# A change to a kernel

A Trainium2 kernel in Tile for eight cores. Each change is traced through the code before it is run; then its result is given, and at the end why.

## The inputs

From the reference program:

~~~python
kernel_name = 'mk_audio_tower_d1_tok_aud1d1024_r4_793f22'
~~~

The reference program's inputs, by name, type and shape, before any split over the cores:

~~~text
x: bfloat16 [16, 4000]
L0_tok_W_h: bfloat16 [512, 32]
L0_tok_b_h: bfloat16 [512]
L0_tok_W_o: bfloat16 [256, 512]
L0_tok_b_o: bfloat16 [256]
L0_tok_W_r: bfloat16 [256, 32]
L0_tok_b_r: bfloat16 [256]
L0_attn_W_dq: bfloat16 [256, 64]
L0_attn_W_uq: bfloat16 [64, 256]
L0_attn_W_dkv: bfloat16 [256, 64]
L0_attn_W_uk: bfloat16 [64, 256]
L0_attn_W_uv: bfloat16 [64, 256]
L0_attn_W_o: bfloat16 [256, 256]
L0_ffn_router_w: bfloat16 [256, 8]
L0_ffn_router_b: bfloat16 [8]
L0_ffn_w1: bfloat16 [8, 256, 1024]
L0_ffn_b1: bfloat16 [8, 1024]
L0_ffn_w2: bfloat16 [8, 1024, 256]
L0_ffn_b2: bfloat16 [8, 256]
~~~

## The kernel

This version passes the check below.

~~~python
import concourse.bass as bass
import concourse.tile as tile
from concourse import mybir
from concourse.replica_groups import get_cc_xor_peer_info
BF = mybir.dt.bfloat16
F32 = mybir.dt.float32
F16 = mybir.dt.float16
I32 = mybir.dt.int32
U32 = mybir.dt.uint32
U16 = mybir.dt.uint16
ACT = mybir.ActivationFunctionType
ALU = mybir.AluOpType
AX = mybir.AxisListType
ENG = mybir.EngineType
MESH = ("core_a", "core_b", "hbm")
NEG = -1.0e30
T = 125
def input_shard_spec():
    return {"x": (MESH, None)}
def kernel(tc, ins, outs):
    nc = tc.nc
    out = outs[0][:, :, :]
    W = {k.replace("L0_", ""): v[tuple(slice(None) for _ in v.shape)] for k, v in ins.items()}
    def after(later, earlier):
        tc.add_manual_dep(later.ins, earlier.ins.name,
                          mybir.DependencyInfo(mybir.DependencyClass.NoSync, mybir.DependencyReason.DATA),
                          reason="issue order")
        return later
    with tc.tile_pool(name="const", bufs=1) as cp, \
            tc.tile_pool(name="work", bufs=2) as wp, \
            tc.tile_pool(name="hid", bufs=4) as hp, \
            tc.tile_pool(name="big", bufs=2) as bp, \
            tc.tile_pool(name="ps", bufs=8, space=bass.MemoryType.PSUM) as pp:
        pid = nc.partition_id()
        xin = cp.tile([T, 4, 16], BF, name="xin")
        nc.sync.dma_start(out=xin[:], in_=W["x"].flatten().rearrange("(t p f) -> p t f", t=4, p=T))
        wh_n = cp.tile([128, 4, 32], BF, name="wh_n")
        nc.scalar.dma_start(out=wh_n[:], in_=W["tok_W_h"].rearrange("(i p) f -> p i f", p=128))
        whT = cp.tile([34, 512], BF, name="whT")
        nc.sync.dma_start(out=whT[32:33, :], in_=W["tok_b_h"].unsqueeze(0))
        wo_n = cp.tile([128, 2, 512], BF, name="wo_n")
        nc.scalar.dma_start(out=wo_n[:], in_=W["tok_W_o"].rearrange("(i p) f -> p i f", p=128))
        wr_n = cp.tile([128, 2, 32], BF, name="wr_n")
        nc.sync.dma_start(out=wr_n[:], in_=W["tok_W_r"].rearrange("(i p) f -> p i f", p=128))
        wrT = cp.tile([34, 256], BF, name="wrT")
        nc.sync.dma_start(out=wrT[32:33, :], in_=W["tok_b_o"].unsqueeze(0))
        nc.sync.dma_start(out=wrT[33:34, :], in_=W["tok_b_r"].unsqueeze(0))
        wd = cp.tile([128, 2, 128], BF, name="wd")
        nc.sync.dma_start(out=wd[:, :, 0:64], in_=W["attn_W_dq"].rearrange("(c p) f -> p c f", p=128))
        nc.sync.dma_start(out=wd[:, :, 64:128], in_=W["attn_W_dkv"].rearrange("(c p) f -> p c f", p=128))
        wu = cp.tile([128, 256], BF, name="wu")
        nc.sync.dma_start(out=wu[0:64, :], in_=W["attn_W_uq"])
        nc.sync.dma_start(out=wu[64:128, :], in_=W["attn_W_uk"])
        wv = cp.tile([128, 256], BF, name="wv")
        nc.sync.dma_start(out=wv[64:128, :], in_=W["attn_W_uv"])
        wo2 = cp.tile([128, 4, 256], BF, name="wo2")
        wo_src = W["attn_W_o"].rearrange("(g j d) f -> j d g f", g=4, j=4)
        wo2_fill = nc.vector.memset(wo2[:], 0.0)
        for j in range(4):
            nc.sync.dma_start(out=wo2[32 * j:32 * j + 16, :, :], in_=wo_src[j])
        rw = cp.tile([128, 2, 8], BF, name="rw")
        nc.sync.dma_start(out=rw[:], in_=W["ffn_router_w"].rearrange("(c p) f -> p c f", p=128))
        rb = cp.tile([128, 8], BF, name="rb")
        nc.sync.dma_start(out=rb[:], in_=W["ffn_router_b"].partition_broadcast(128))
        b1n = cp.tile([8, 1024], BF, name="b1n")
        nc.sync.dma_start(out=b1n[:], in_=W["ffn_b1"])
        b2r = cp.tile([128, 8, 256], BF, name="b2r")
        nc.sync.dma_start(out=b2r[:].rearrange("p e f -> p (e f)"), in_=W["ffn_b2"].flatten().partition_broadcast(128))
        w1 = cp.tile([128, 8, 2, 1024], BF, name="w1")
        w2 = cp.tile([128, 8, 8, 256], BF, name="w2")
        for e in range(8):
            nc.sync.dma_start(out=w1[:, e], in_=W["ffn_w1"][e].rearrange("(c p) f -> p c f", p=128))
            nc.sync.dma_start(out=w2[:, e], in_=W["ffn_w2"][e].rearrange("(c p) f -> p c f", p=128))
        filler = cp.tile([128, 500], BF, name="filler")
        nc.vector.memset(filler[:], 0.0)
        ident = cp.tile([128, 128], BF, name="ident")
        nc.gpsimd.memset(ident[:], 1.0)
        nc.gpsimd.affine_select(out=ident[:], in_=ident[:], pattern=[[-1, 128]], compare_op=ALU.is_equal,
                                fill=0.0, base=0, channel_multiplier=1)
        xcT = cp.tile([34, 500], BF, name="xcT")
        after(wo2_fill, nc.vector.memset(xcT[:], 1.0))
        maskS = cp.tile([T, T], BF, name="maskS")
        nc.vector.memset(maskS[:], 0.0)
        nc.gpsimd.affine_select(out=maskS[:], in_=maskS[:], pattern=[[-1, T]], compare_op=ALU.is_ge,
                                fill=NEG, base=0, channel_multiplier=1)
        maskT = cp.tile([T, T], BF, name="maskT")
        nc.vector.memset(maskT[:], 0.0)
        last_select = nc.gpsimd.affine_select(out=maskT[:], in_=maskT[:], pattern=[[1, T]], compare_op=ALU.is_ge,
                                              fill=NEG, base=0, channel_multiplier=-1)
        onecol = cp.tile([128, 4, 32], F32, name="onecol_src")
        nc.vector.memset(onecol[:], 0.0)
        nc.vector.memset(onecol[:, :, 16:17], 1.0)
        ones32 = cp.tile([T, 32], BF, name="ones32")
        nc.vector.memset(ones32[:], 1.0)
        epsc = cp.tile([128, 1], F32, name="epsc")
        nc.vector.memset(epsc[:], 1e-5)
        wuq = cp.tile([128, 4, 4, 32], BF, name="wuq")
        mpad = cp.tile([T, 4, 4, 128], BF, name="mpad")
        vpad = cp.tile([T, 4, 16, 32], BF, name="vpad")
        for t_ in (wuq, mpad, vpad):
            after(nc.gpsimd.memset(t_[:], 0.0), last_select)
        indic = cp.tile([128, 1], F32, name="indic")
        indb = cp.tile([128, 128], BF, name="indb")
        nc.vector.tensor_mul(indb[:], ident[:], onecol[:].rearrange("p a b -> p (a b)"))
        nc.vector.tensor_reduce(out=indic[:], in_=indb[:], axis=AX.X, op=ALU.add)
        def warm(n):
            fbank = bank([128, 512])
            for _ in range(n):
                nc.tensor.matmul(fbank[:, 0:500], lhsT=filler[:, 0:128], rhs=filler[:], start=True, stop=True)
        def bank(shape, dt=F32):
            return pp.tile(shape, dt, name="bank_b" if dt == BF else "bank_f", tag="bank")
        table_silu = nc.scalar.preload_act_table_set("silu_and_others")
        with tc.manual_schedule(engines={ENG.PE}):
            warm(7)
            pt = bank([128, 512], BF)
            for i in range(4):
                nc.tensor.transpose(pt[0:32, i * 128:(i + 1) * 128], wh_n[:, i, :], ident[:])
            nc.vector.tensor_copy(whT[0:32, :], pt[0:32, 0:512])
            pt = bank([128, 512], BF)
            for t in range(4):
                nc.tensor.transpose(pt[0:16, t * 128:t * 128 + T], xin[:, t, :], ident[0:T, 0:T])
            nc.vector.tensor_copy(xcT[0:16, :].rearrange("p (t q) -> p t q", t=4),
                                  pt[0:16, :].rearrange("p (t q) -> p t q", t=4)[:, :, 0:T])
            woT = cp.tile([128, 4, 256], BF, name="woT")
            for i in range(2):
                pt = bank([128, 512], BF)
                for c in range(4):
                    nc.tensor.transpose(pt[:, c * 128:(c + 1) * 128], wo_n[:, i, c * 128:(c + 1) * 128], ident[:])
                nc.vector.tensor_copy(woT[:, :, i * 128:(i + 1) * 128], pt[:].rearrange("p (c f) -> p c f", c=4))
            hidT = cp.tile([128, 4, 500], BF, name="hidT")
            for c in range(4):
                ph = bank([128, 512])
                nc.tensor.matmul(ph[:, 0:500], lhsT=whT[0:33, c * 128:(c + 1) * 128], rhs=xcT[0:33, :],
                                 start=True, stop=True)
                silu = after(nc.scalar.activation(hidT[:, c, :], ph[:, 0:500], ACT.Silu), table_silu)
                if c == 0:
                    pt = bank([128, 256], BF)
                    for i in range(2):
                        nc.tensor.transpose(pt[0:32, i * 128:(i + 1) * 128], wr_n[:, i, :], ident[:])
                    nc.vector.tensor_copy(wrT[0:32, :], pt[0:32, 0:256])
            nc.gpsimd.tensor_copy(wuq[:, :, :, 0:16], wu[:].rearrange("p (g j d) -> p g j d", g=4, j=4))
        table_exp = after(nc.scalar.preload_act_table_set("natural_log_exp_and_others"), silu)
        def act(dst, src, func=ACT.Identity, **kw):
            return after(nc.scalar.activation(dst, src, func, **kw), table_exp)
        hs = cp.tile([T, 4, 256], F32, name="hs")
        parts = [cp.tile([T, 2, 256], BF, name=f"part{n}") for n in range(2)]
        xn = cp.tile([T, 4, 256], BF, name="xn")
        x2n = cp.tile([T, 4, 256], BF, name="x2n")
        x2T = cp.tile([128, 500, 2], BF, name="x2T")
        xnT = [cp.tile([128, 2, 250], BF, name=f"xnT{b}") for b in range(2)]
        cT = [cp.tile([128, 250], BF, name=f"cT{b}") for b in range(2)]
        QT = [cp.tile([128, 4, 250], BF, name=f"QT{b}") for b in range(2)]
        KT = [cp.tile([128, 4, 250], BF, name=f"KT{b}") for b in range(2)]
        oTs = [cp.tile([128, 4, 250], BF, name=f"oT{b}") for b in range(2)]
        PTs = [(bp.tile([128, 4, 4, 250], BF, name="big")[0:T], cp.tile([T, 4, 4, T], BF, name=f"PT1_{b}")) for b in range(2)]
        mview = mpad[:].rearrange("p t g (j r) -> p t j g r", r=32)
        def normalise_rows(srcs, dst):
            return scale_rows(srcs, dst, *row_moments(srcs)[0:2])
        def row_moments(srcs):
            n = len(srcs)
            mv = wp.tile([T, 2, 2], F32, name="mv")
            for i, src in enumerate(srcs):
                st = wp.tile([T, 6], F32, name="st")
                nc.vector.bn_stats(st[:], src)
                aggr = nc.vector.bn_aggr(mv[:, i, :], st[:])
            rstd = wp.tile([T, 2], F32, name="rstd")
            act(rstd[:, 0:n], mv[:, 0:n, 1], ACT.Ln, bias=epsc[0:T, :])
            final = act(rstd[:, 0:n], rstd[:, 0:n], ACT.Exp, scale=-0.5)
            return mv, rstd, aggr, final
        def scale_rows(srcs, dst, mv, rstd):
            for i, src in enumerate(srcs):
                last = nc.vector.tensor_scalar(dst[:, i, :], src, mv[:, i, 0:1], rstd[:, i:i + 1], ALU.subtract, ALU.mult)
            return last
        def transpose_rows(src, dstT, n):
            pt = bank([128, 2, n, 128], BF)
            for i in range(n):
                for c in range(2):
                    nc.tensor.transpose(pt[:, c, i, 0:T], src[:, i, c * 128:(c + 1) * 128], ident[0:T, 0:T])
            act(dstT.rearrange("p c (i q) -> p c i q", i=n), pt[:, :, :, 0:T])
        phs = []
        def tokens():
            phs.extend(bank([T, 256]) for _ in range(4))
            def part(c, ts):
                for t in ts:
                    if c < 0:
                        nc.tensor.matmul(phs[t][:], lhsT=xcT[0:34, t * T:(t + 1) * T], rhs=wrT[0:34, :], start=True, stop=False)
                    else:
                        nc.tensor.matmul(phs[t][:], lhsT=hidT[:, c, t * T:(t + 1) * T], rhs=woT[:, c, :], start=False, stop=(c == 3))
            for c, ts in [(-1, range(4))] + [(c, (0, 1)) for c in range(3)] + [(0, (2,)), (3, (0, 1)), (0, (3,))] + [(c, (2, 3)) for c in range(1, 4)]:
                part(c, ts)
            for b in range(2):
                normal = normalise_rows([phs[2 * b + i][:] for i in range(2)], xn[:, 2 * b:2 * b + 2, :])
            return normal
        def keep_tokens(b, behind):
            for t in range(2 * b, 2 * b + 2):
                after(act(hs[:, t, :], phs[t][:]), behind)
            if b == 1:
                nc.gpsimd.tensor_copy(parts[0][:], hs[:, 2:4])
                nc.gpsimd.tensor_sub(parts[1][:], hs[:, 2:4], parts[0][:])
        def project(b):
            transpose_rows(xn[:, 2 * b:2 * b + 2, :], xnT[b][:], 2)
            yield
            pc = bank([128, 250])
            for c in range(2):
                nc.tensor.matmul(pc[:], lhsT=wd[:, c, :], rhs=xnT[b][:, c, :], start=(c == 0), stop=(c == 1))
            keep_tokens(b, act(cT[b][:], pc[:]))
            yield
            for a in range(2):
                pq, pk = bank([128, 512]), bank([128, 512])
                for p_, r in ((pq, slice(0, 64)), (pk, slice(64, 128))):
                    for g in (2 * a, 2 * a + 1):
                        nc.tensor.matmul(p_[:, (g % 2) * 250:(g % 2) * 250 + 250],
                                         lhsT=wuq[r, g].rearrange("p j d -> p (j d)"), rhs=cT[b][r, :],
                                         start=True, stop=True)
                qd, kd = (t_[b][:, 2 * a:2 * a + 2, :].rearrange("p g q -> p (g q)") for t_ in (QT, KT))
                if b == 0:
                    nc.vector.tensor_copy(qd, pq[:, 0:500])
                else:
                    act(qd, pq[:, 0:500])
                act(kd, pk[:, 0:500], bias=indic[:])
                yield
        def values(b):
            for t in range(2 * b, 2 * b + 2):
                pv = bank([T, 256])
                nc.tensor.matmul(pv[:], lhsT=cT[b][64:128, (t % 2) * T:(t % 2 + 1) * T], rhs=wv[64:128, :], start=True, stop=True)
                act(vpad[:, t, :, 0:16], pv[:].rearrange("p (h d) -> p h d", h=16))
        def scores(gs, jp, n, moff, mask, lhs, rhs, ps):
            ps += [bank([T, 512]) for _ in range(2)]
            for jj in range(2):
                dst = ps[jj][:, 0:500].rearrange("p (g k) -> p g k", k=n)
                nc.tensor.matmul(dst[:, :, moff:moff + T], lhsT=ident[0:T, 0:T],
                                 rhs=mask[:].unsqueeze(1).to_broadcast([T, len(gs), T]),
                                 start=True, stop=False, skip_group_check=True)
            yield False
            for gi, g in enumerate(gs):
                for jj in range(2):
                    j = jp * 2 + jj
                    nc.tensor.matmul(ps[jj][:, gi * n:(gi + 1) * n], lhsT=lhs(j, g), rhs=rhs(j, g),
                                     start=False, stop=True, skip_group_check=True)
                if g != gs[-1]:
                    yield False
            ps[:] = [p[:, 0:500].rearrange("p (g k) -> p g k", k=n) for p in ps]
        def units(*gens):
            gens = list(gens)
            while gens:
                gens = [g_ for g_ in gens if not next(g_)]
        A, G01, G23 = [0, 1, 2, 3], [0, 1], [2, 3]
        def max_units(b, jp):
            for qt, gs in ((1, G01), (0, A), (1, G23)) if b == 0 else ((0, A), (1, G01), (1, G23)):
                t, nk = 2 * b + qt, (T if qt == 0 else 250)
                ps = []
                yield from scores(gs, jp, nk, nk - T, maskS,
                                  lambda j, g: QT[b][32 * j:32 * j + 32, g, qt * T:(qt + 1) * T],
                                  lambda j, g: KT[b][32 * j:32 * j + 32, g, 0:nk], ps)
                for jj in range(2):
                    nc.vector.tensor_reduce(out=mview[:, t, 2 * jp + jj, gs[0]:gs[-1] + 1, 16], in_=ps[jj],
                                            axis=AX.X, op=ALU.max, negate=True)
                yield True
        def put_max(b, qt, gs):
            t, g0, g1 = 2 * b + qt, gs[0], gs[-1] + 1
            pm = bank([128, 4, T])
            for g in gs:
                nc.tensor.matmul(pm[:, g, :], lhsT=mpad[:, t, g, :], rhs=ident[0:T, 0:T], start=True, stop=True)
            qsl = QT[b][:, g0:g1, qt * T:(qt + 1) * T]
            return nc.vector.tensor_add(qsl, qsl, pm[:, g0:g1, :])
        def prob_units(b, jp):
            for kt, gs in ((0, G01), (0, G23), (1, A)):
                nq, q0 = (250, 0) if kt == 0 else (T, T)
                ps = []
                yield from scores(gs, jp, nq, 0, maskT,
                                  lambda j, g: KT[b][32 * j:32 * j + 32, g, kt * T:(kt + 1) * T],
                                  lambda j, g: QT[b][32 * j:32 * j + 32, g, q0:q0 + nq], ps)
                for jj in range(2):
                    act(PTs[b][kt][:, gs[0]:gs[-1] + 1, 2 * jp + jj, :], ps[jj], ACT.Exp, scale=0.25)
                yield True
        OS = {}
        def weigh(b, a, kt):
            if kt == 0:
                OS[b, a] = ([bank([128, 512]) for _ in range(2)], {})
            os_, first = OS[b, a]
            for s in (1, 0):
                for g in range(2):
                    c0 = g * 250 + (125 if kt else 0)
                    nq = T if kt else 250
                    for j in range(4):
                        i = nc.tensor.matmul(os_[s][32 * j:32 * j + 32, c0:c0 + nq],
                                             lhsT=vpad[:, 2 * b + kt, 8 * a + 4 * g + j, :] if s == 0 else ones32[:],
                                             rhs=PTs[b][kt][:, 2 * a + g, j, :], start=(s, j) not in first, stop=True,
                                             skip_group_check=True, tile_position=(0, 32 * j))
                        if (s, j) in first:
                            after(i, first[s, j])
                        else:
                            first[s, j] = i
        def divide(b, a, q0=0, q1=250, behind=None):
            o_, r_ = (p[:, 0:500].rearrange("p (g q) -> p g q", g=2)[:, :, q0:q1] for p in OS[b, a][0])
            rs = wp.tile([128, 2, 250], F32, name="rs")
            if behind is not None:
                after(nc.vector.reciprocal(rs[:], r_), behind)
            else:
                act(rs[:, :, q0:q1], r_, ACT.Ln)
                act(rs[:, :, q0:q1], rs[:, :, q0:q1], ACT.Exp, scale=-1.0)
            nc.vector.tensor_mul(oTs[b][:, 2 * a:2 * a + 2, q0:q1], o_, rs[:, :, q0:q1])
        def weigh_tile(b, h):
            OS[b, h] = [bank([128, 512]) for _ in range(2)]
            for s in (1, 0):
                for g in range(4):
                    for kt in range(h + 1):
                        for j in range(4):
                            i = nc.tensor.matmul(OS[b, h][s][32 * j:32 * j + 32, g * T:(g + 1) * T],
                                                 lhsT=vpad[:, 2 * b + kt, 4 * g + j, :] if s == 0 else ones32[:],
                                                 rhs=PTs[b][kt][:, g, j, (h - kt) * T:(h - kt + 1) * T], start=(g + kt == 0), stop=(kt == h),
                                                 skip_group_check=True, tile_position=(0, 32 * j))
                            if g + kt == 0:
                                first[j] = i
                            elif kt == 0:
                                after(i, first[j])
        first = {}
        def divide_tile(b, h):
            o_, r_ = (p[:, 0:500] for p in OS[b, h])
            rs = wp.tile([128, 2, 250], F32, name="rs")[:].rearrange("p g q -> p (g q)")
            act(rs, r_, ACT.Ln)
            act(rs, rs, ACT.Exp, scale=-1.0)
            nc.vector.tensor_mul(oTs[b][:, :, h * T:(h + 1) * T], *(v.rearrange("p (g q) -> p g q", g=4) for v in (o_, rs)))
        prs = {}
        def residual(t):
            prs[t] = bank([T, 256])
            for n in range(2):
                nc.tensor.matmul(prs[t][:], lhsT=ident[0:T, 0:T], rhs=parts[n][:, t % 2, :], start=(n == 0), stop=False, skip_group_check=True)
        moments = {}
        def out_proj(ts):
            for t in ts:
                summed = t in prs
                pr = prs[t] if summed else bank([T, 256])
                for g in range(4):
                    nc.tensor.matmul(pr[:], lhsT=oTs[t // 2][:, g, t % 2 * T:(t % 2 + 1) * T], rhs=wo2[:, g, :],
                                     start=(g == 0 and not summed), stop=(g == 3), skip_group_check=True)
                if not summed:
                    nc.vector.tensor_add(hs[:, t, :], hs[:, t, :], pr[:])
            if summed:
                moments[t] = row_moments([prs[t][:]])
            else:
                normalise_rows([hs[:, t, :] for t in ts], x2n[:, ts[0]:ts[-1] + 1, :])
        def scale_sum(t):
            return scale_rows([prs[t][:]], x2n[:, t:t + 1, :], *moments[t][0:2])
        def keep_sum(t):
            after(act(hs[:, t, :], prs[t][:]), moments[3][3])
        def norm2(ts):
            transpose_rows(x2n[:, ts[0]:ts[-1] + 1, :], x2T[:, ts[0] * T:(ts[-1] + 1) * T, :].rearrange("p q c -> p c q"), len(ts))
        lg = cp.tile([T, 4, 8], F32, name="lg")
        top = cp.tile([T, 4, 8], F32, name="top")
        topi = cp.tile([T, 4, 8], U32, name="topi")
        topf = cp.tile([T, 4, 2], F32, name="topf")
        pick = cp.tile([T, 4, 2, 8], F32, name="pick")
        both = cp.tile([T, 4, 8], BF, name="both")
        ex = cp.tile([T, 4, 10], F32, name="ex")
        last_exp = []
        picked = []
        def iota(shape, pattern, cm, dt, name, base=0):
            t_ = cp.tile(shape, dt, name=name)
            after(nc.gpsimd.iota(t_[:], pattern, base=base, channel_multiplier=cm, allow_small_or_imprecise_dtypes=True), last_select)
            return t_
        def route(ts):
            n_t, sl = len(ts), slice(ts[0], ts[-1] + 1)
            early = nc.gpsimd if ts[0] == 0 else nc.vector
            pl = bank([T, n_t, 8])
            for i, t in enumerate(ts):
                for c in range(2):
                    nc.tensor.matmul(pl[:, i, :], lhsT=x2T[:, t * T:(t + 1) * T, c], rhs=rw[:, c, :], start=(c == 0), stop=(c == 1))
            nc.vector.tensor_add(lg[:, sl, :], pl[:], rb[0:T, :].unsqueeze(1).to_broadcast([T, n_t, 8]))
            for t in ts:
                nc.vector.max(top[:, t, :], lg[:, t, :])
            for t in ts:
                nc.vector.max_index(topi[:, t, :], top[:, t, :], lg[:, t, :])
            nc.vector.tensor_copy(topf[:, sl, :], topi[:, sl, 0:2])
            nc.vector.tensor_tensor(pick[:, sl], iota8[:].unsqueeze(1).unsqueeze(1).to_broadcast([T, n_t, 2, 8]),
                                    topf[:, sl, :].unsqueeze(3).to_broadcast([T, n_t, 2, 8]), ALU.is_equal)
            picked.append(nc.vector.tensor_add(both[:, sl, :], pick[:, sl, 0, :], pick[:, sl, 1, :]))
            yield
            pr = bank([T, n_t, 8])
            nc.tensor.matmul(pr[:], lhsT=tri[:], rhs=both[:, sl, :], start=True, stop=False, skip_group_check=True)
            prev = [(t, slice(0, n_t), n_t) for t in range(ts[0])] + [(ts[0], slice(1, 2), 1)] * (n_t - 1)
            for n, (t, cols, w) in enumerate(prev):
                nc.tensor.matmul(pr[:, cols, :], lhsT=ones[:], rhs=both[:, t, :].unsqueeze(1).to_broadcast([T, w, 8]),
                                 start=False, stop=(n == len(prev) - 1), skip_group_check=True)
            place01 = wp.tile([T, n_t, 2], F32, name=f"place01_{n_t}")
            nc.vector.scalar_tensor_tensor(place01[:], both[:, sl, 0:2], -1000.0, pr[:, :, 0:2], ALU.mult, ALU.add)
            for i in range(n_t):
                early.tensor_scalar(hot01[:, 0, ts[0] + i, :], iota128m[:], place01[:, i, 0:1], None, ALU.is_equal)
            prod = wp.tile([T, n_t, 2, 8], F32, name=f"prod{n_t}")
            nc.vector.tensor_mul(prod[:], pick[:, sl], pr[:].unsqueeze(2).to_broadcast([T, n_t, 2, 8]))
            nc.vector.tensor_reduce(out=rank[:, 2 * ts[0]:2 * ts[-1] + 2], in_=prod[:].rearrange("p t k e -> p (t k) e"), axis=AX.X, op=ALU.add)
            if ts[0] == 0:
                yield
            for n in range(2 * ts[0], 2 * ts[-1] + 2):
                after(nc.vector.tensor_scalar(spot[:, n, :], iota128[:], rank[:, n:n + 1], None, ALU.is_equal), picked[-1])
            for i in range(n_t):
                nc.gpsimd.tensor_scalar(hot01[:, 1, ts[0] + i, :], iota128m[:], place01[:, i, 1:2], None, ALU.is_equal)
            nc.gpsimd.tensor_mul(ptok[:, sl], pick[:, sl], tokoff[:, sl].unsqueeze(2).unsqueeze(3).to_broadcast([T, n_t, 2, 8]))
            nc.vector.tensor_sub(ex[:, sl, 0:8], lg[:, sl, :], top[:, sl, 0:1].to_broadcast([T, n_t, 8]))
            nc.vector.tensor_sub(ex[:, sl, 8:10], top[:, sl, 0:2], top[:, sl, 0:1].to_broadcast([T, n_t, 2]))
            last_exp.append(act(ex[:, sl, :], ex[:, sl, :], ACT.Exp))
            yield
        NX = 7
        NT = 8 + NX
        rank = cp.tile([T, 8], F32, name="rank")
        spot = cp.tile([T, 8, 128], F16, name="spot")
        ptok = cp.tile([T, 4, 2, 8], F16, name="ptok")
        pgate = cp.tile([T, 4, 2, 8], F16, name="pgate")
        gate2 = cp.tile([T, 4, 2], F32, name="gate2")
        tok16 = [cp.tile([128, 8, 8], F16, name=f"tok16_{i}") for i in range(2)]
        slot_tok = [cp.tile([128, 8], F32, name=f"slot_tok{i}") for i in range(2)]
        slot_gate = [cp.tile([128, 8], F32, name=f"slot_gate{i}") for i in range(2)]
        idx = [cp.tile([128, 8, 8], U16, name=f"idx{i}") for i in range(2)]
        NF = NT - 2
        te = cp.tile([1, 9], I32, name="te")
        b1s = cp.tile([128, 8, 8], F32, name="b1s")
        b1x = cp.tile([128, 8, 8], F32, name="b1x")
        xspot = cp.tile([T, 8, 128], F16, name="xspot")
        xcols = cp.tile([T, 8, 16], F16, name="xcols")
        hot01 = cp.tile([T, 2, 4, 128], BF, name="hot01")
        acc = []
        def place(i, spots, cols, n_cols):
            pt = bank([128, n_cols])
            for n in range(8):
                nc.tensor.matmul(pt[:], lhsT=spots[:, n, :], rhs=cols(n), start=(n == 0), stop=(n == 7))
            nc.vector.tensor_mul(tok16[i][:], block[:].unsqueeze(2).to_broadcast([128, 8, 8]),
                                 pt[:, 0:8].unsqueeze(1).to_broadcast([128, 8, 8]))
            yield
            pi = bank([128, 8, 8])
            nc.tensor.matmul(pi[:].rearrange("p c s -> p (c s)"), lhsT=fold[:].rearrange("p r l -> p (r l)"),
                             rhs=tok16[i][:].rearrange("p c s -> p (c s)"), start=True, stop=True)
            nc.vector.tensor_copy(idx[i][:], pi[:].rearrange("p c s -> p s c"))
            nc.vector.tensor_copy(slot_tok[i][:], pt[:, 0:8])
            if n_cols > 8:
                nc.vector.tensor_copy(slot_gate[i][:], pt[:, 8:16])
        def place_gates(i, spots, gates):
            pt = bank([128, 8])
            for n in range(8):
                nc.tensor.matmul(pt[:], lhsT=spots[:, n, :], rhs=gates(n), start=(n == 0), stop=(n == 7))
            nc.vector.tensor_copy(slot_gate[i][:], pt[:])
        def bias_columns(dst, pick_e):
            pb = bank([128, 8, 8])
            for f in range(8):
                nc.tensor.matmul(pb[:, f, :], lhsT=b1n[:, f * 128:(f + 1) * 128], rhs=pick_e, start=True, stop=True)
            nc.vector.tensor_copy(dst[:], pb[:])
        def gates():
            den = wp.tile([T, 4], F32, name="den")
            nc.vector.tensor_reduce(out=den[:], in_=ex[:, :, 0:8], axis=AX.X, op=ALU.add)
            nc.vector.reciprocal(den[:], den[:])
            nc.vector.tensor_mul(gate2[:], ex[:, :, 8:10], den[:].unsqueeze(2).to_broadcast([T, 4, 2]))
            nc.vector.tensor_mul(pgate[:], pick[:], gate2[:].unsqueeze(3).to_broadcast([T, 4, 2, 8]))
            place_gates(0, spot, lambda n: pgate[:, n // 2, n % 2, :])
        def overflow():
            pn = bank([8, 1])
            for t in range(4):
                nc.tensor.matmul(pn[:], lhsT=both[:, t, :], rhs=ones[:, 0:1], start=(t == 0), stop=(t == 3))
            over = wp.tile([8, 3], F32, name="over")
            nc.vector.tensor_scalar(over[:], thr[:], pn[:], None, ALU.is_lt)
            more = wp.tile([8, 1], F32, name="more")
            nc.vector.tensor_reduce(out=more[:], in_=over[:], axis=AX.X, op=ALU.add)
            ub = wp.tile([8, 8], BF, name="ub")
            nc.vector.tensor_scalar(ub[:], upper[:], more[:], None, ALU.mult)
            yield
            pstart = bank([T, 8])
            nc.tensor.matmul(pstart[:], lhsT=ones[0:8, :], rhs=ub[:], start=True, stop=True)
            pse = bank([8, 1])
            nc.tensor.matmul(pse[:], lhsT=ub[:], rhs=ones[0:8, 0:1], start=True, stop=True)
            starts = wp.tile([8, 2], F32, name="starts")
            nc.vector.tensor_copy(starts[:, 0:1], pse[:])
            nc.vector.tensor_add(starts[:, 1:2], starts[:, 0:1], more[:])
            lt = wp.tile([8, 8], F32, name="lt")
            nc.vector.tensor_scalar(lt[:], iota8e[:], starts[:, 1:2], None, ALU.is_lt)
            ohe = wp.tile([8, 8], BF, name="ohe")
            nc.vector.scalar_tensor_tensor(ohe[:], iota8e[:], starts[:, 0:1], lt[:], ALU.is_ge, ALU.mult)
            yield
            pe_ = bank([1, 9])
            nc.tensor.matmul(pe_[:, 0:8], lhsT=evec[:], rhs=ohe[:], start=True, stop=True)
            nc.tensor.matmul(pe_[:, 8:9], lhsT=ones[0:8, 0:1], rhs=ohe[:, NF - 8:NF - 7], start=True, stop=True)
            nc.vector.tensor_copy(te[:], pe_[:])
            bias_columns(b1x, ohe[:])
            prod = wp.tile([T, 8, 8], F32, name="prodx")
            nc.vector.tensor_mul(prod[:].rearrange("p (t k) e -> p t k e", k=2), pick[:],
                                 pstart[:].unsqueeze(1).unsqueeze(1).to_broadcast([T, 4, 2, 8]))
            tile_of = wp.tile([T, 8], F32, name="tile_of")
            nc.vector.tensor_reduce(out=tile_of[:], in_=prod[:], axis=AX.X, op=ALU.add)
            q = wp.tile([T, 3, 8], F32, name="q")
            for i in range(3):
                nc.vector.tensor_scalar(q[:, i, :], rank[:], 128.0 * (i + 1), None, ALU.is_ge)
            q12 = wp.tile([T, 8], F32, name="q12")
            nc.vector.tensor_add(q12[:], q[:, 1, :], q[:, 2, :])
            nc.vector.tensor_add(tile_of[:], tile_of[:], q12[:])
            nc.vector.tensor_add(q12[:], q12[:], q[:, 0, :])
            spare = wp.tile([T, 8], F32, name="spare")
            nc.vector.scalar_tensor_tensor(spare[:], q12[:], -128.0, rank[:], ALU.mult, ALU.add)
            low = wp.tile([T, 8], F32, name="low")
            nc.vector.tensor_scalar(low[:], q[:, 0, :], -1000.0, 1000.0, ALU.mult, ALU.add)
            nc.vector.tensor_add(spare[:], spare[:], low[:])
            yield
            for n in range(4):
                nc.vector.tensor_scalar(xspot[:, n, :], iota128[:], spare[:, n:n + 1], None, ALU.is_equal)
            yield
            for n in range(4, 8):
                nc.vector.tensor_scalar(xspot[:, n, :], iota128[:], spare[:, n:n + 1], None, ALU.is_equal)
            tile_hot = wp.tile([T, 8, 8], F16, name="tile_hot")
            nc.vector.tensor_tensor(tile_hot[:], iota8[:].unsqueeze(1).to_broadcast([T, 8, 8]),
                                    tile_of[:].unsqueeze(2).to_broadcast([T, 8, 8]), ALU.is_equal)
            nc.vector.tensor_mul(xcols[:, :, 0:8].rearrange("p (t k) e -> p t k e", k=2), tile_hot[:].rearrange("p (t k) e -> p t k e", k=2),
                                 tokoff[:].unsqueeze(2).unsqueeze(3).to_broadcast([T, 4, 2, 8]))
            nc.vector.tensor_mul(xcols[:, :, 8:16], tile_hot[:], gate2[:].rearrange("p t k -> p (t k)").unsqueeze(2).to_broadcast([T, 8, 8]))
            yield
            yield from place(1, xspot, lambda n: xcols[:, n, :], 16)
        hTs, ybs, sels, xgs, regs = {}, {}, {}, {}, {}
        def fetch(s):
            xgs[s] = cp.tile([128, 128, 2], BF, name=f"xg{s}")
            nc.gpsimd.indirect_copy(xgs[s][:], x2T[:], idx[s // 8][:, s % 8, :], i_know_this_is_slow=True)
        def load_dve(s):
            return nc.vector.value_load(te[0:1, s - 8:s - 7], min_val=0, max_val=7)
        def fetch01(e):
            px = bank([128, 2, 128])
            for c in range(2):
                for t in range(4):
                    nc.tensor.matmul(px[:, c, :], lhsT=x2n[:, t, c * 128:(c + 1) * 128], rhs=hot01[:, e, t, :],
                                     start=(t == 0), stop=(t == 3))
            xgs[e] = cp.tile([128, 128, 2], BF, name=f"xg{e}")
            act(xgs[e][:].rearrange("p s c -> p c s"), px[:])
        def up(s, table):
            if s >= 8:
                regs[s] = nc.tensor.value_load(te[0:1, s - 8:s - 7], min_val=0, max_val=7)
                w1x = bp.tile([128, 4, 4, 250], BF, name="big")[:].rearrange("p a b c -> p (a b c)")[:, 0:2048].rearrange("p (c f) -> p c f", c=2)
                nc.vector.tensor_copy(w1x.rearrange("p c f -> p (c f)"), w1[:, bass.ds(load_dve(s), 1), :, :].rearrange("p o c f -> p (o c f)"))
            hT = hp.tile([128, 8, 128], BF, name="hT")
            for half in range(2):
                ph = bank([128, 4, 128])
                for fi in range(4):
                    f = half * 4 + fi
                    for c in range(2):
                        cols = slice(f * 128, (f + 1) * 128)
                        nc.tensor.matmul(ph[:, fi, :],
                                         lhsT=w1[:, s, c, cols] if s < 8 else w1x[:, c, cols],
                                         rhs=xgs[s][:, :, c], start=(c == 0), stop=(c == 1))
                for fi in range(4):
                    f = half * 4 + fi
                    bias = b1s[:, f, s:s + 1] if s < 8 else b1x[:, f, s - 8:s - 7]
                    after(nc.scalar.activation(hT[:, f, :], ph[:, fi, :], ACT.Gelu, bias=bias), table)
            hTs[s] = hT
        def down(s):
            py = bank([128, 256])
            for f in range(8):
                nc.tensor.matmul(py[:], lhsT=hTs[s][:, f, :],
                                 rhs=w2[:, s, f, :] if s < 8 else
                                 w2[:, bass.ds(regs[s], 1), f, :].rearrange("p o f -> p (o f)"), start=(f == 0), stop=(f == 7))
            ybs[s] = hp.tile([128, 256], BF, name="yb")
            b2 = b2r[:, s, :] if s < 8 else b2r[:, bass.ds(load_dve(s), 1), :].rearrange("p o f -> p (o f)")
            nc.vector.tensor_add(ybs[s][:], py[:], b2)
        def select(s):
            sels[s] = hp.tile([128, 500], F16, name="sel")
            i, j = s // 8, s % 8
            t0 = 0 if s < 8 else T
            nc.vector.tensor_scalar(sels[s][:, t0:], iota1000[:, t0:], slot_tok[i][:, j:j + 1], slot_gate[i][:, j:j + 1], ALU.is_equal, ALU.mult)
        def spread(s):
            if s not in sels:
                select(s)
            sel = sels[s]
            for t in range(0 if s < 8 else 1, 4):
                nc.tensor.matmul(acc[t // 2][:, t % 2, :], lhsT=sel[:, t * T:(t + 1) * T], rhs=ybs[s][:], start=(s == 0 and t % 2 == 0),
                                 stop=(s == (7 if t == 0 else NF - 1)), skip_group_check=True)
        def experts():
            table_gelu = after(nc.scalar.preload_act_table_set("gelu_and_others"), last_exp[-1])
            fetch01(0)
            first = place(0, spot, lambda n: ptok[:, n // 2, n % 2, :], 8)
            next(first)
            fetch01(1)
            beyond = overflow()
            up(0, table_gelu)
            next(first, None)
            fetch(2)
            next(beyond)
            up(1, table_gelu)
            gates()
            acc.extend(bank([T, 2, 256]) for _ in range(2))
            next(beyond)
            for s in range(8):
                expert_step(s, table_gelu)
                if s < 5:
                    next(beyond, None)
                if s == 4:
                    for s_ in range(8, NF):
                        fetch(s_)
            return table_gelu
        def expert_step(s, table):
            down(s)
            if s + 3 < 8:
                fetch(s + 3)
            if s + 2 < NF:
                up(s + 2, table)
            spread(s)
        all_ = cp.tile([T, 4, 8, 256], BF, name="every")
        every = [all_[:, t] for t in range(4)]
        def send(cc, pieces):
            for t in dict.fromkeys(p[1] for p in pieces):
                nc.vector.tensor_add(every[t][:, 0, :], hs[:, t, :], acc[t // 2][:, t % 2, :])
            for arm in tc.SwitchCoreId([ENG.Pool]):
                base = arm.logical - arm.logical % 8
                routes = {r: get_cc_xor_peer_info(base + r, r, node_id_4=arm.node_id_4) for r in range(1, 8)}
                r = arm.logical % 8
                if r == 0 and pieces[0][0] == 0:
                    cc.wait_entry_barrier(synchronizes=[])
                for n, t, lo, hi in pieces:
                    if r:
                        cc.remote_dma(every[t][lo:hi, r, :], every[t][lo:hi, 0, :], remote_sem=cc.sems[n], pid=routes[r].peer_pid,
                                      routing_id=routes[r].peer_routing_id, dma_engine_mask=routes[r].peer_dma_mask)
                    else:
                        cc.wait_inc(cc.sems[n], sum(v.peer_dma_mask.bit_count() for v in routes.values()),
                                    acquire=[every[t][lo:hi, 1:8, :]])
        with tc.manual_schedule(engines={ENG.PE}):
            normal = tokens()
            tri = cp.tile([T, T], BF, name="tri")
            ones = cp.tile([T, T], BF, name="ones")
            upper = cp.tile([8, 8], F32, name="upper")
            for t_, v in ((tri, 1.0), (ones, 1.0), (upper, 1.0)):
                after(nc.gpsimd.memset(t_[:], v), last_select)
            for t_, n in ((tri, T), (upper, 8)):
                nc.gpsimd.affine_select(out=t_[:], in_=t_[:], pattern=[[1, n]], compare_op=ALU.is_ge,
                                        fill=0.0, base=-1, channel_multiplier=-1)
            iota8 = iota([T, 8], [[1, 8]], 0, F32, "iota8")
            iota128 = iota([T, 128], [[1, 128]], 0, F16, "iota128")
            iota128m = iota([T, 128], [[1, 128]], 0, F16, "iota128m", base=-1000)
            tokoff = iota([T, 4], [[2 * T, 4]], 2, F32, "tokoff")
            fold = cp.tile([128, 8, 16], F16, name="fold")
            block = cp.tile([128, 8], F16, name="block")
            chosen = cp.tile([128, 8, 16], F16, name="chosen")
            after(nc.gpsimd.memset(chosen[:], 1.0), last_select)
            nc.gpsimd.affine_select(out=chosen[:], in_=chosen[:], pattern=[[-16, 8], [-1, 16]], compare_op=ALU.is_equal,
                                    fill=0.0, base=0, channel_multiplier=1)
            iota8e = iota([8, 8], [[1, 8]], 0, F32, "iota8e")
            iota1000 = iota([128, 500], [[2, 500]], 0, F16, "iota1000")
            thr = iota([8, 3], [[128, 3]], 0, F32, "thr", base=128)
            evec = iota([8, 1], [[0, 1]], 1, BF, "evec")
            warm(7)
            x0, x1 = project(0), project(1)
            for _ in range(2):
                next(x0)
                warm(2)
            (m0, m0_), (m1, m1_) = ([max_units(b, jp) for jp in range(2)] for b in range(2))
            (p0_, p0), (p1, p1_) = ([prob_units(b, jp) for jp in range(2)] for b in range(2))
            with nc.allow_low_precision("zeros and a one"):
                for half in (4, 2, 1):
                    lanes = cp.tile([128, half, 16], F16, name=f"lanes{half}")
                    src = chosen if half == 4 else lanes_
                    nc.gpsimd.tensor_add(lanes[:], src[:, 0:half], src[:, half:2 * half])
                    lanes_ = lanes
                for half in (8, 4, 2, 1):
                    dst = cp.tile([128, 8, half], F16, name=f"blocks{half}") if half > 1 else block[:].unsqueeze(2)
                    src = chosen if half == 8 else blocks
                    nc.gpsimd.tensor_add(dst if half == 1 else dst[:], src[:, :, 0:half], src[:, :, half:2 * half])
                    blocks = dst
            nc.gpsimd.tensor_copy(fold[:], lanes_[:].to_broadcast([128, 8, 16]))
            next(x0)
            warm(2)
            units(m0)
            next(x0)
            warm(1)
            units(m0_)
            next(x1)
            units(m0)
            next(x1)
            units(m0_)
            next(x1)
            put_max(0, 1, G01)
            units(m0)
            next(x1)
            put_max(0, 0, A)
            units(m0_, p0_)
            units(m1, p0)
            put_max(0, 1, G23)
            units(m1_, p0_)
            units(m1, p0)
            put_max(1, 0, A)
            units(m1_, p0_)
            values(0)
            units(m1, p0)
            put_max(1, 1, G01)
            units(m1_, p1)
            weigh(0, 0, 0)
            weigh(0, 0, 1)
            divide(0, 0)
            values(1)
            units(p1_)
            weigh(0, 1, 0)
            weigh(0, 1, 1)
            divide(0, 1, behind=put_max(1, 1, G23))
            warm(1)
            units(p1, p1_)
            warm(1)
            units(p1, p1_)
            weigh_tile(1, 0)
            divide_tile(1, 0)
            out_proj([0, 1])
            weigh_tile(1, 1)
            divide_tile(1, 1)
            residual(2)
            out_proj([2])
            residual(3)
            norm2([0, 1])
            warm(1)
            out_proj([3])
            after(scale_sum(2), moments[3][2])
            scale_sum(3)
            warm(1)
            r0, r1 = route([0, 1]), route([2, 3])
            next(r0)
            warm(3)
            norm2([2])
            bias_columns(b1s, ident[0:8, 0:8])
            warm(1)
            norm2([3])
            for t in (2, 3):
                keep_sum(t)
            warm(2)
            next(r0)
            next(r1)
            warm(6)
            next(r0)
            next(r1)
            warm(1)
            table_gelu = experts()
        many = nc.values_load(te[0:1, 8:9], min_val=0, max_val=1)
        ov = out.flatten().rearrange("(r t p d) -> t p r d", r=8, t=4, p=T)
        last = [(2 * t - 1 + i, t, *((0, 64), (64, T))[i]) for t in range(1, 4) for i in range(2)]
        with tc.collective(replica_groups=[list(range(8))], shared_outs=[e_[:, 1:8, :] for e_ in every], sems=7) as cc:
            send(cc, [(0, 0, 0, T)])
            with tc.manual_schedule(engines={ENG.PE}):
                for s in range(8, NF - 2):
                    expert_step(s, table_gelu)
                down(NF - 2)
                for s in (NF - 2, NF - 1):
                    select(s)
                down(NF - 1)
                spread(NF - 2)
            with tc.If(many > 0):
                with tc.manual_schedule(engines={ENG.PE}):
                    for s in range(NF, NT):
                        fetch(s)
                        up(s, table_gelu)
                    for step in (down, spread):
                        for s in range(NF, NT):
                            step(s)
            with tc.manual_schedule(engines={ENG.PE}):
                spread(NF - 1)
            send(cc, last)
        with tc.If(pid == 0):
            nc.sync.dma_start(out=ov[0], in_=every[0])
            nc.scalar.dma_start(out=ov[1:4, :, 0].rearrange("t p d -> p t d"), in_=all_[:, 1:4, 0, :])
            for n, t, lo, hi in last:
                (nc.sync if n % 2 == 1 else nc.scalar).dma_start(out=ov[t][lo:hi, 1:8], in_=every[t][lo:hi, 1:8, :])
~~~

## The check

Each version is built for the chip and then run in the instruction-level simulator with its race detector on. The run must end, and the outputs must be finite and agree with the reference within bounds. A version can fail by a data race, a semaphore race, a deadlock, NaN or inf, wrong values, a read of memory that it has not written, or a refusal by the build. The simulator fills memory that was never written with NaN and refuses most reads of bytes that still belong to an earlier tile. Tile gives a tile its slot at its first write; tiles of one tag take their slots in the order in which the code first writes them, while other ready work may be reordered; a deadlock over slots is found when the kernel is built. The race detector takes semaphore waits and drains, with what follows from them, as order. Queue order serves between TensorE's matmuls and transposes, except in the row-tile case below; on another engine it does not order a compute instruction's write after an earlier compute instruction's read, whatever the distance. It also counts as data races, when nothing orders them, two engines on one PSUM bank and 32-partition quadrant, reads included; two matmuls from different row tiles of one tiling mode into one bank and quadrant; and two Pool instructions in which different Q7 cores both read or both write the same 16 partitions, the cores being counted from each operand's start partition. A wait on an engine's compute instruction covers its earlier compute instructions. Most reads of SBUF or PSUM bytes last written under another tensor's name are refused, padding included.

## Change 1, to the kernel above

~~~diff
--- before.py
+++ after.py
@@ -411,7 +411,7 @@
         slot_tok = [cp.tile([128, 8], F32, name=f"slot_tok{i}") for i in range(2)]
         slot_gate = [cp.tile([128, 8], F32, name=f"slot_gate{i}") for i in range(2)]
         idx = [cp.tile([128, 8, 8], U16, name=f"idx{i}") for i in range(2)]
-        NF = NT - 2
+        NF = NT - 4
         te = cp.tile([1, 9], I32, name="te")
         b1s = cp.tile([128, 8, 8], F32, name="b1s")
         b1x = cp.tile([128, 8, 8], F32, name="b1x")
@@ -667,9 +667,9 @@
             units(m0_)
             next(x1)
             put_max(0, 1, G01)
-            units(m0)
             next(x1)
             put_max(0, 0, A)
+            units(m0)
             units(m0_, p0_)
             units(m1, p0)
             put_max(0, 1, G23)
~~~

### Trace

1. Inventory of the diff.
 - Hunk 1: `NF = NT - 4` turns NF from 13 into 11 (NX = 7, NT = 15). It touches the `ohe[:, NF - 8:NF - 7]` column, the fetch range, the `expert_step` bounds, the `stop` flags on `acc`, and the contents of `tc.If(many > 0)`. Tags: `yb`, `sel`, `hT`, `big`, `bank`.
 - Hunk 2: the third `units(m0)` moves from before the fourth `next(x1)` to after `put_max(0, 0, A)`. It touches `QT[0]`, `mpad` and `bank`.

2. Does `many` still guard the right slots? `te[0:1, 8:9]` comes from `ones[0:8, 0:1]` against `ohe[:, 3:4]`, which is 1 when overflow tile 3, slot 11, has an expert. Tiles are numbered contiguously through `starts`, so a zero there means slots 11 to 14 are all empty. The guarded range is `range(NF, NT)` = 11..14. They match.

3. Main loop by hand. In `experts()`, s = 0 issues `up(2)`, s = 4 fetches 8, 9 and 10, s = 6 issues `up(8)`, s = 7 issues `up(9)`. After the first send, `range(8, NF - 2)` is just 8: `down(8)`, `up(10)`, `spread(8)`. Then come `down(9)`, selects 9 and 10, `down(10)`, `spread(9)`, the If, `spread(10)`. Every slot 0..10 gets one up, one down and one spread. In the If, 11..14 get fetch, up, down and spread. Nothing is missed or doubled, and `xg11`..`xg14` are written by the `fetch(s)` just before each `up`.

4. Accumulation flags: `stop=(s == (7 if t == 0 else NF - 1))` now closes at s = 10, traced after the If. `start` is only at s = 0 on even t, so no new bit clearing occurs. The Trainium skill says in its PSUM page that `first_mm` clears the bits and `last_mm` has no observable effect. Closed.

5. Does the larger If exhaust `yb`? The pool `hid` has 4 slots. `ybs[10]` stays live until `spread(NF - 1)` after the If. The loop `for step in (down, spread)` runs four downs first: yb11, yb12 and yb13 take three slots and yb14 has none.
 - If yb14 could only follow yb10, this would deadlock, since yb10 is released outside the If.
 - Its writer is `nc.vector.tensor_add(ybs[s][:], py[:], b2)`. The matmuls of `down(14)` only need a `py` bank. PE then proceeds to `spread(11)`, which reads yb11 and sel11; neither needs yb14.
 - After `spread(11)` yb11 is free inside the If. VectorE is not under manual schedule, so `select(11)` may pass the waiting add.
 - Slots come from a free pool, not strict rotation: `acc` holds two of the eight `bank` slots while far more than six later banks are written. yb14 takes yb11's slot.

6. `sel` in the same block: sel10 is held; sel11, 12, 13 fill the rest, and sel14 waits for `spread(11)`, which precedes `spread(14)` on PE. Likely no cycle.

7. `hT`: `down(10)` has read hT10 before the If, so four ups fit four slots. `big`: two slots, four `w1x`; w1x13 waits for the matmuls of `up(11)`, earlier on PE. `bank`: two for `acc`, six others; each `ph` is drained by Gelu into a free hT, and at most `py14` waits long. Four PE register values from `regs[s]` live at once instead of two; no register limit is stated, and indices stay within 0..7 by `min_val`/`max_val`.

8. Hunk 2: which unit moves? For b = 0 the order is (1, G01), (0, A), (1, G23). The moved call is the third, qt = 1, G23, jp = 0. It reads `QT[0]` groups 2..3, columns 125..249. `put_max(0, 0, A)` adds into columns 0..124 of all groups. Disjoint, so the maxima still come from unshifted Q.

9. Does `put_max(0, 0, A)` have its inputs? It reads `mpad[:, 0]`, filled by the second units of m0 and m0_, both still earlier. The moved unit writes `mpad[:, 1]` groups 2..3, read first by `put_max(0, 1, G23)`, which remains later. `p0_` first reads kt = 0, G01, whose shifts come from `put_max(0, 1, G01)` and `put_max(0, 0, A)`, both ahead.

10. Banks around the move: `next(x1)` takes pq and pk, `put_max` one, `units(m0)` two; each consumer is an ACT or DVE instruction needing no later PE work. `project(1)` still gets exactly four `next` calls. In `scores`, jj = 0 and jj = 1 row tiles go to separate banks `ps[jj]`. Closed.

11. Weighing: no stale data, flag fault or unordered access emerged. The riskiest access is the write of yb14 inside the If, closed by `spread(11)` following `down(14)` on PE without needing it. The remaining doubt is slot reuse wholly inside an If. The forecast is a pass.

Verdict before the run: it passes the check (chance of passing: 77 in 100).

### Result

The version deadlocked.

~~~text
concourse.bass_interp.DeadlockException: Deadlock detected!
Tile yb_2669 (needed by I-2461, BassTileConditionalBlock from kernel.py::740) is waiting for a slot of tag 'yb' (without tag= or offset=, a tile's tag is its name) of pool 'hid' (bufs=4); only 1 of that tag's slots is held (by yb_2446), but this control-flow block can't start until as many are free as its body uses.
If the tiles on a line above must be live at the same time, raise bufs= for their tag or give some of them another tag.
Core 0, ins I-2763, InstMatmult from kernel.py::565 deadlocked waiting for instruction I-2757, InstMatmult from kernel.py::565 to start in instruction I-2763
Core 0, ins I-2764, InstMatmult from kernel.py::565 deadlocked waiting for instruction I-2759, InstMatmult from kernel.py::565 to start in instruction I-2764
Core 0, ins I-2767, InstTensorTensor from kernel.py::601 deadlocked waiting for instruction I-2763, InstMatmult from kernel.py::565 to complete in instruction I-2767
Core 0, ins I-2768, InstTensorTensor from kernel.py::601 deadlocked waiting for instruction I-2764, InstMatmult from kernel.py::565 to complete in instruction I-2768
Core 0, ins I-2769, InstTensorTensor from kernel.py::601 deadlocked waiting for instruction I-2765, Inst
~~~

## Trying a fix

The message says that the block at line 740, `with tc.If(many > 0):`, cannot start until as many `yb` slots are free as its body uses; `hid` has 4 and yb_2446 holds one. yb_2446 is likely yb10, written by `down(NF - 1)` and read by `spread(NF - 1)` after the If. With `NF = NT - 4` the body runs four downs, so it uses 4 while 3 are free. Step 5 wrongly let yb14 reuse yb11's slot. The same count hits `sel`: sel10 is held and the body has four; `bank` may follow, with two slots held by `acc` and twelve tiles instead of six. A repair can shrink each body's use. Two Ifs of two slots each restore the body that passed; a larger `bufs` would leave `bank` in doubt. The tail of the message is cut.

~~~diff
--- before.py
+++ after.py
@@ -738,12 +738,13 @@
                 down(NF - 1)
                 spread(NF - 2)
-            with tc.If(many > 0):
-                with tc.manual_schedule(engines={ENG.PE}):
-                    for s in range(NF, NT):
-                        fetch(s)
-                        up(s, table_gelu)
-                    for step in (down, spread):
-                        for s in range(NF, NT):
-                            step(s)
+            for s0 in (NF, NF + 2):
+                with tc.If(many > 0):
+                    with tc.manual_schedule(engines={ENG.PE}):
+                        for s in range(s0, s0 + 2):
+                            fetch(s)
+                            up(s, table_gelu)
+                        for step in (down, spread):
+                            for s in range(s0, s0 + 2):
+                                step(s)
             with tc.manual_schedule(engines={ENG.PE}):
                 spread(NF - 1)
~~~

Each If now uses two `yb`, two `sel`, two `hT`, two `big` and at most six `bank` slots. With yb10, sel10 and the two `acc` banks held outside, the totals are 3, 3, 2, 2 and 8, all within the pools, as in the passing kernel. Both Ifs test `many`, so slots 11 to 14 stay guarded together. The new risk is a second conditional block inside the collective, or a fault in the moved score unit that the deadlock hid. Chance of passing: 84 in 100.

The patched version passed the check.

The run confirms that two blocks of two slots, with `NF = NT - 4` kept, clear the deadlock; it was not run on a chip. It cures the fault and gives up overlap between slots 11 and 12 and slots 13 and 14. "The same count hits `sel`" is not shown by the run: the message names only `yb`. No run tested the `units(m0)` move alone.

## Why change 1 failed

The deciding rule comes from the message: a control-flow block starts only when the slots that its body still has to take are free together, so a slot released inside the body does not make up for one held across it by a tile that the body does not use. The held slot is freed only by a matmul behind the block, which closes the cycle. The passing kernel was protected by NF = 13: two body tiles plus one held make three of four.

On a chip. The build stops while the instructions are being ordered, so no program exists and nothing reaches a chip.

The trace in hindsight. Step 5 met the right tiles and then dismissed them with "After `spread(11)` yb11 is free inside the If". It treated the block as ordinary instructions, although the block is scheduled as one unit.

Step 6 leaned on the same recycling for `sel`. The message does not name `sel`, and the patched version makes only two in each block, so the runs leave step 6 open. They leave the `bank` and `big` parts of step 7 open too, since each block of the patched version makes six bank tiles instead of twelve and two `w1x` tiles instead of four.

Step 11 carried the doubt about reuse inside the block into a pass. Steps 8 to 10 on the moved `units(m0)` agree with the result: the patched version keeps that move.

To carry over. When a change moves more work into a `tc.If` body, then for each tag with a tile that the body does not use but that is held across it for a reader after the block, add all the tiles the body uses to those held, and compare the sum with `bufs`; do not count on a slot freed inside the block to make up for one held across it.
